# A change to a kernel

A Trainium2 kernel in Tile. Each change is traced through the code before it is run; then its result is given, and at the end why.

## The inputs

From the reference program:

~~~python
kernel_name = 'mk_conv_preact_d4_conv_nhwc192_1dd14b'
~~~

The reference program's inputs, by name, type and shape:

~~~text
x: float32 [8, 56, 56, 192]
L0_conv_p_w: float32 [576, 192]
L0_conv_p_b: float32 [576]
L0_conv_q_w: float32 [576, 192]
L0_conv_q_b: float32 [576]
L0_conv_v_w: float32 [576, 192]
L0_conv_v_b: float32 [576]
L0_conv_o_w: float32 [192, 576]
L0_conv_o_b: float32 [192]
L0_conv_slope: float32 [1, 576]
L0_conv_t1_w0: float32 [32, 1]
L0_conv_t1_b0: float32 [32]
L0_conv_t1_ws: float32 [3, 32, 32]
L0_conv_t1_bs: float32 [3, 32]
L0_conv_t1_wo: float32 [576, 32]
L0_conv_t1_bo: float32 [576]
L0_conv_t2_w0: float32 [32, 1]
L0_conv_t2_b0: float32 [32]
L0_conv_t2_ws: float32 [3, 32, 32]
L0_conv_t2_bs: float32 [3, 32]
L0_conv_t2_wo: float32 [576, 32]
L0_conv_t2_bo: float32 [576]
L1_conv_gamma: float32 [192]
L1_conv_beta: float32 [192]
L1_conv_w_qkv: float32 [192, 576]
L1_conv_b_qkv: float32 [576]
L1_conv_rel_table: float32 [169, 6]
L1_conv_w_proj: float32 [192, 192]
L1_conv_b_proj: float32 [192]
L1_conv_mask_matrix: float32 [64, 49, 49]
L2_conv_W_in: float32 [192, 384]
L2_conv_b_in: float32 [384]
L2_conv_conv_w: float32 [384, 1, 3, 3]
L2_conv_ln_g: float32 [384]
L2_conv_ln_b: float32 [384]
L2_conv_W_out: float32 [384, 192]
L2_conv_b_out: float32 [192]
L3_conv_dw_kernel: float32 [7, 7, 1, 192]
L3_conv_dw_bias: float32 [192]
L3_conv_ln_gamma: float32 [192]
L3_conv_ln_beta: float32 [192]
L3_conv_w0: float32 [192, 768]
L3_conv_b0: float32 [768]
L3_conv_w1: float32 [768, 192]
L3_conv_b1: float32 [192]
L3_conv_gamma: float32 [192]
~~~

## The kernel

This version passes the check below. Parts that the changes do not touch are left out, as marked.

~~~python
from contextlib import ExitStack
import numpy as np
import concourse.bass as bass
import concourse.tile as tile
from concourse import mybir
from concourse.masks import make_identity
from concourse._compat import with_exitstack
F32 = mybir.dt.float32
AF = mybir.ActivationFunctionType
ALU = mybir.AluOpType
AX = mybir.AxisListType
PSUM = bass.MemoryType.PSUM
# ... lines 13 to 19 stand in the diff
DCH = [(0, 128), (128, 128), (256, 128), (384, 128), (512, 64)]
NSUB = D1 // 64
PASSES = [((0, 1), (0, 1, 2, 3)), ((2, 3), (4, 5, 6, 7)), ((4,), (8,))]
# ... lines 23 to 28 stand in the diff
_CHANNELS = {
    "x": -1, "L0_conv_p_w": 1, "L0_conv_q_w": 1, "L0_conv_v_w": 1, "L0_conv_o_w": 0, "L0_conv_o_b": 0,
    "L1_conv_gamma": 0, "L1_conv_beta": 0, "L1_conv_w_qkv": 0, "L1_conv_w_proj": 1, "L1_conv_b_proj": 0,
    "L2_conv_W_in": 0, "L2_conv_W_out": 1, "L2_conv_b_out": 0,
    "L3_conv_dw_kernel": -1, "L3_conv_dw_bias": 0, "L3_conv_ln_gamma": 0, "L3_conv_ln_beta": 0,
# ... lines 34 to 36 left out
C2 = 384
EXP = 768
NPAIR = H // 2
NB = NPAIR + 3
WS = 64
QR = 56 * 64
OP = 2 * WS
BAND = 4 * OP
BL = BAND + OP
CG = 16
# ... lines 47 to 50 left out
NH = NT // 2
NTH = NH // TT
PH = NPAIR // 2
QT = [(h0, k, min(4, (28 - h0) // 2)) for h0 in range(0, 28, 8) for k in range(min(4, (28 - h0) // 2))]
QROW = {28 * s + h0 + nk * r + k: 28 * s + h0 + 2 * k + r for s in range(2) for h0, k, nk in QT for r in range(2)}
# ... lines 56 to 62 stand in the diff
VOFF = {}
NV = 0
for _n, _k in _VECS:
    VOFF[_n] = NV
    NV += _k
# ... lines 68 to 72 left out
def kernel_body(ctx: ExitStack, tc: tile.TileContext, a: dict, out: bass.AP):
    nc = tc.nc
    nimg = a["x"].shape[0]
    const = ctx.enter_context(tc.tile_pool(name="const", bufs=1))
    dram = ctx.enter_context(tc.tile_pool(name="dram", bufs=1, space=DRAM))
    def load_halves(pool, src, name):
        t = pool.tile([128, 3, NH], F32, name=name)
        for s in range(2):
            nc.sync.dma_start(
                t[64 * s:64 * s + 64], src.rearrange("(j p) n -> p j n", p=64)[:, :, s * NH:(s + 1) * NH]
            )
        return t
    def resident(name, eng=nc.sync, pool=const):
# ... lines 86 to 88 left out
    vecs = resident("vecs")
    gmath = resident("gmath")
    def vec(name, i=0, rows=128):
        o = VOFF[name] + i
        return vecs[0:rows, o:o + 1]
    ident = const.tile([128, 128], F32, name="ident")
    make_identity(nc, ident)
    eps5 = const.tile([128, 1], F32, name="eps5")
    nc.gpsimd.memset(eps5, 1e-5)
    eps6 = const.tile([128, 1], F32, name="eps6")
    nc.gpsimd.memset(eps6, 1e-6)
    lsb = const.tile([128, 3], F32, name="lsb")
# ... lines 101 to 126 left out
                ps = psum.tile([128, 512], F32, name=name, tag="mm", bufs=3)
# ... lines 128 to 146 left out
        for _ in steps:
# ... lines 148 to 151 left out
    def ln_var(st, nch, pool):
        P, _, n, _ = st.shape
        new = lambda name: pool.tile([P, 2, PH], F32, name=name)[:, :, 0:n]
# ... lines 155 to 162 left out
    def ln_rows(mean, var, eps, pool):
        P, _, n = var.shape
        new = lambda name: pool.tile([P, 2, PH], F32, name=name)[:, :, 0:n]
        rs, mr = new("ln_rs"), new("ln_mr")
        nc.scalar.activation(rs, var, AF.Sqrt, bias=eps[0:P])
# ... lines 168 to 172 left out
    def toeplitz_rows(psum, pool, rows):
# ... lines 174 to 200 left out
            nc.vector.tensor_scalar(h, pos, vec(m + "w0", 0, 32), vec(m + "b0", 0, 32), ALU.mult, ALU.add)
# ... lines 202 to 234 left out
        parts = [z[toep_row(0):].rearrange("(s k) n -> k s n", k=64) for z in (left, right)]
        def row(i, w0):
# ... lines 237 to 269 left out
        def add(g):
            bm = pool.tile([128, 3, 2, 2, 2, WN], F32, name="bmt", bufs=1)
            for h in range(HEADS):
                nc.vector.tensor_tensor(
                    bm[:, h % 3, h // 3], mks[g].rearrange("p (z y) m -> p y z m", z=2),
                    bt[:, h:h + 1].unsqueeze(1).to_broadcast([128, 2, 2, WN]), ALU.add,
                )
            nc.gpsimd.dma_start(bmask[g], bm.rearrange("p a b y z m -> p (a b y z m)"))
# ... lines 278 to 294 left out
        of = [psum.tile([128, 2, 512], F32, name=n, tag="qv")[:, 0, 0:1] for n in ("gh_m", )]
# ... lines 296 to 303 left out
        of.append(psum.tile([128, 2, 512], F32, name="gh_v", tag="qv")[:, 0, 0:1])
        nc.tensor.matmul(of[1], gmath, d, start=True, stop=True)
        nc.scalar.activation(sc, of[1], AF.Sqrt, bias=eps5)
# ... lines 307 to 379 left out
    def layer0_gate(g, o, x, xn, pool, psum, w_p, w_o, fresh):
        def project(t, u):
            c = 2 * g + u
            ps = psum.tile([128, 2, 512], F32, name="pj", bufs=1)
            for j in range(3):
                for s in range(2):
                    nc.tensor.matmul(
                        ps[:, s, 0:TT], w_p[64 * s:64 * s + 64, j, 128 * c:128 * c + 128],
                        xn[64 * s:64 * s + 64, j, bass.ts(t, TT)], start=(j == 0), stop=(j == 2),
                    )
            return ps
        def silu(u, ps, pp):
            nc.scalar.activation(pp[:, u], ps[:, :, 0:TT], AF.Silu, bias=vec("p_b", 2 * g + u))
        def turn(t, s, pp):
# ... lines 394 to 398 left out
            xs = pp[:, :, s].rearrange("p u (i w) -> p u i w", i=7)
            ot = ot.rearrange("p i (u w) -> p u i w", u=2)[:, :, 0:7, 0:W]
            nc.vector.tensor_tensor(xs, xs, ot, ALU.mult)
        def out(t, j, pp):
# ... lines 403 to 409 left out
            xs = x[:, j, bass.ts(t, TT)]
# ... lines 411 to 414 left out
        new = lambda: pool.tile([128, 2, 2, TT], F32, name="pp", bufs=1)
# ... lines 416 to 436 left out
    def layer0_gate_last(o, x, xn, pool, psum, w_p, w_o):
        c = 4
        d0, M = DCH[c]
        for t in range(0, NTH, 2):
# ... lines 441 to 459 left out
            for j in range(3):
                if j == 0:
                    ys = [psum.tile([128, TT], F32, name="y") for _ in range(2)]
                else:
                    both = psum.tile([128, 2, 512], F32, name="yl", tag=("pj", "ot")[j - 1], bufs=1)
# ... lines 465 to 471 left out
                if j == 0:
                    for u in range(2):
                        xs = x[:, j, bass.ts(t + u, TT)]
                        nc.vector.tensor_tensor(xs, xs, ys[u], ALU.add)
                else:
                    xs = x[:, j, t * TT:(t + 2) * TT].rearrange("p (u n) -> p u n", u=2)
# ... lines 478 to 481 left out
    def layer0_mix(pool, raws, psum, ops, w_p, w_o, loaded):
# ... lines 483 to 533 left out
        for _ in range(2):
# ... lines 535 to 539 left out
        for b in range(nimg):
            for p, (chunks, subs) in enumerate(PASSES):
# ... lines 542 to 552 left out
                if p == 2 and b + 1 < nimg:
                    x.append(load(b + 1))
                for i, at in enumerate(range(0, 64 // nu * len(subs), 8)):
                    layer0_products(ops[n % 2], nu, lcs[n], rcs[n])
                    part = 64 * (nu - 1) + W
                    if p < 2:
                        nc.scalar.copy(os[p][0:part, at:at + 8], ops[n % 2][0:part])
                    else:
                        nc.scalar.copy(
# ... lines 562 to 572 left out
                    elif p or i in (4, 5, 6, 7, 8, 9, 11, 12, 14):
# ... lines 574 to 583 left out
    def layer1_weights(pool, psum):
        w_qkv = resident("w_qkv", nc.gpsimd, pool)
        w_proj = resident("w_proj", nc.gpsimd, pool)
        ones2 = pool.tile([128, 128], F32, name="ones2", bufs=1)
        nc.gpsimd.memset(ones2, 0.0)
# ... lines 589 to 620 stand in the diff
            ps = psum.tile([128, 2, 512], F32, name="wmean", tag="qv")[:, 0, 0:C]
            for j in range(3):
                nc.tensor.matmul(ps, ones2, w_qkv[:, j, cs], start=(j == 0), stop=(j == 2))
            nc.vector.tensor_tensor(
                w_qkv[:, :, cs], w_qkv[:, :, cs], ps.unsqueeze(1).to_broadcast([128, 3, C]), ALU.subtract
            )
        nc.gpsimd.dma_start(wgd, w_qkv)
    def rolled(dram_image, tile_image, g, store, queues=(nc.sync,)):
        d = dram_image.rearrange("(j p) (h w) -> p j h w", p=64, w=W)
        g0 = 7 * g
        for s, rows in ((0, ((g0, g0 + 7),)), (1, ((21, 25), (25, 28)) if g == 3 else ((g0, g0 + 7),))):
            for h0, h1 in rows:
# ... lines 633 to 638 left out
    def in_slots(xr, at):
        v = xr[:, at:at + GW]
        dims = [list(d) for d in v.ap]
        return bass.AP(v.tensor, v.offset, [dims[0], [PW, 4], [64, 2], [1, WN]])
    def in_pairs(z):
        return z.rearrange("p (k z t) -> p k z t", z=2, t=WN)
    def layer1_norm(b, x, pool, psum, consts, first=False):
        ones32, sel = consts[4:]
        xr = pool.tile([128, XR], F32, name="xr")
        blocks = xr[:, 0:12 * GW].rearrange("p (g j n) -> p g j n", j=3, g=4)
        pads = xr[:, 0:12 * GW].rearrange("p (a n) -> p a n", n=PW)
        nc.gpsimd.memset(pads[:, :, WN:64], 0.0)
        nc.gpsimd.memset(xr[:, 12 * GW:], 0.0)
        rs = pool.tile([128, TT], F32, name="rs1", bufs=1)
        msq = pool.tile([128, TT], F32, name="msq", bufs=1)
        yield xr
        sc, sh = scsh1[:, 0, b:b + 1], scsh1[:, 1, b:b + 1]
        def windows(g):
            xg = x[:, :, 7 * g:7 * g + 7]
            copies = []
            for j in range(3):
                for z, nw in ((0, 4), (1, 3)):
                    dst = blocks[:, g, j].rearrange("p (k n) -> p k n", n=PW)[:, 0:nw, 64 * z:64 * z + WN]
                    src = xg[:, j, :, 3 + 28 * z:3 + 28 * z + 7 * nw].rearrange("p i (w j) -> p w i j", j=7)
# ... lines 663 to 673 left out
        def squares(g, sq):
            for z in range(2):
                src = blocks[:, g].rearrange("p c (k n) -> p c k n", n=PW)[:, :, :, 64 * z:64 * z + WN]
# ... lines 677 to 687 left out
        def scaled(g):
            bp = psum.tile([128, 512], F32, name="rstd", tag="mm", bufs=3)[:, 0:TT]
            nc.tensor.matmul(bp, sel[32 * g:32 * g + 32], rs[32 * g:32 * g + 32], start=True, stop=True)
            for z in range(2):
                xs = blocks[:, g].rearrange("p c (k n) -> p c k n", n=PW)[:, :, :, 64 * z:64 * z + WN]
                by = bp[:, 4 * WN * z:4 * WN * (z + 1)].rearrange("p (k t) -> p k t", t=WN)
                by = by.unsqueeze(1).to_broadcast([128, 3, 4, WN])
                nc.vector.tensor_tensor(xs, xs, by, ALU.mult)
        for g0, n in ((0, 1), (1, 1), (2, 2)) if first else ((0, 2), (2, 2)):
            sqs = []
            for g in range(g0, g0 + n):
                yield from windows(g)
                sqs.append(pool.tile([128, 2, 3, 4 * WN], F32, name="sq", bufs=2))
                yield from squares(g, sqs[-1])
            ps = psum.tile([128, 512], F32, name="stat", tag="mm", bufs=3)
            for j in range(3):
                for k in range(n):
                    nc.tensor.matmul(
                        in_pairs(ps[32 * k:32 * k + 32, 0:TT]), ones32, in_slots(xr, (3 * (g0 + k) + j) * GW),
# ... lines 707 to 712 left out
            rows = slice(64, 64 + 32 * n)
            for z in range(2):
                src = in_pairs(ps[0:32 * n, 0:TT])[:, :, z]
                nc.scalar.activation(
                    msq[rows, 4 * WN * z:4 * WN * (z + 1)].rearrange("p (k t) -> p k t", t=WN), src, AF.Square
                )
            to = slice(32 * g0, 32 * (g0 + n))
            nc.vector.tensor_tensor(rs[to], ps[rows, 0:TT], msq[rows], ALU.subtract)
            yield
            if first:
                yield from finish(to)
# ... lines 724 to 726 left out
        if first:
            return
        yield from finish(slice(0, 128))
        for g in range(4):
            scaled(g)
# ... lines 732 to 772 stand in the diff
            for y, hh, r, p, z in np.ndindex(2, 2, 3, 2, 2):
                at = WN * (2 * (2 * y + p) + z)
                nc.tensor.matmul(
                    S[64 * p:64 * p + WN, 8 * r + 4 * hh + 2 * y + z, 0:WN],
                    qk[s][32 * r:32 * r + 32, 0, hh, at:at + WN], qk[s][32 * r:32 * r + 32, 1, hh, at:at + WN],
                    start=True, stop=True,
                )
            ev = es[g % 2][s][:, :, 0:WN]
            nc.vector.tensor_tensor(ev, S[:, :, 0:WN], bm, ALU.add)
            mx = pool.tile([128, 24], F32, name="mx")
            nc.vector.tensor_reduce(mx, ev, AX.X, ALU.max)
            nc.gpsimd.tensor_tensor(ev, ev, mx.unsqueeze(2).to_broadcast([128, 24, WN]), ALU.subtract)
        def exponents(s):
            ev = es[g % 2][s][:, :, 0:WN]
            nc.scalar.activation(ev, ev, AF.Exp)
        def shares(s):
            ev = es[g % 2][s][:, :, 0:WN]
            sm = pool.tile([128, 24], F32, name="sm")
            nc.vector.tensor_reduce(sm, ev, AX.X, ALU.add)
            nc.vector.reciprocal(sm, sm)
# ... lines 793 to 805 stand in the diff
            for k in range(4):
                at = 8 * i + 2 * k
                nc.tensor.transpose(
                    tp[:, 128 * k:128 * k + 128], e[:, at:at + 2].rearrange("p a b -> p (a b)"), ident
                )
            dst = et[:, 4 * i:4 * i + 4].rearrange("p a b -> p (a b)")
            if i % 2 == 0:
                nc.scalar.copy(dst, tp)
            else:
# ... lines 815 to 849 stand in the diff
            T=[lambda s=s, i=i: turn(s, i) for s in range(2) for i in range(3)],
            P=[lambda s=s: mix(s) for s in range(2)], R=[lambda j=j: project(j) for j in range(3)],
        ), [lambda j=j: statistics(j) for j in range(3)]
    def layer2_image(b, xpool, queue):
        x = xpool.tile([128, 3, R2, W], F32, name="x2")
        nc.gpsimd.memset(x[0:64, :, 0], 0.0)
        nc.gpsimd.memset(x[64:128, :, R2 - 3:R2], 0.0)
        src = x2[b].rearrange("(j p) (h w) -> p j h w", p=64, w=W)
        queue.dma_start(x[0:64, :, 1:R2], src[:, :, 0:R2 - 1])
        queue.dma_start(x[64:128, :, 0:R2 - 3], src[:, :, R2 - 1:H])
        return x
    def layer2_scale(b, x, pool):
# ... lines 862 to 864 left out
        tc.keep_in_program_order(nc.vector.tensor_scalar(xn[:, :, :, 0:W], x, sc, sh, ALU.mult, ALU.add))
# ... lines 866 to 868 left out
    def layer2_in(b, xn, pool, psum, w_in, b_in, halfway):
        pt = pool.tile([128, C2, P2], F32, name="pt")
        nh = R2 // 2
        for i in range(nh):
            ns = 2 if i + nh < P2 else 1
            ps = psum.tile([128, 2, 512], F32, name="pin")
            for j in range(3):
                for s in range(ns):
                    nc.tensor.matmul(
                        ps[:, s, 0:C2], xn[64 * s:64 * s + 64, j, 2 * i:2 * i + 2].rearrange("p h w -> p (h w)"),
# ... lines 879 to 882 left out
            dst = bass.AP(pt.tensor, pt.offset + i, [dims[0], [nh, ns], [P2, C2]])
            nc.vector.tensor_tensor(dst, ps[:, 0:ns, 0:C2], b_in[:, v, 0:ns], ALU.add)
# ... lines 885 to 889 left out
        nc.sync.dma_start(pd[b][:, n:C2], pt[:, n:C2])
    def layer2_mix(first):
        band = a["band2"]
        with ExitStack() as st:
# ... lines 894 to 896 left out
            NG = nimg * NPAIR
# ... lines 898 to 901 left out
            def load(g):
                cs = slice(g * CG2, (g + 1) * CG2)
                wt = pool.tile([128, CG2, 256], F32, name="wt2")
                src = bass.AP(band.tensor, band.offset + g * CG2 * BL2, [[1, 128], [BL2, CG2], [1, 256]])
# ... lines 906 to 913 left out
            def front(c4, wt, zc):
                ps = psum.tile([128, 2, 512], F32, name="cv2")
                for i in range(4):
                    dst = ps[:, i // 2, NG * (i % 2):NG * (i % 2 + 1)].rearrange("p (b n) -> p b n", n=NPAIR)
# ... lines 918 to 922 left out
                loc, rows, sums = (
# ... lines 924 to 939 left out
            def back(c4, yc, loc, sums):
# ... lines 941 to 948 left out
                for i in range(2):
                    src = ps[:, i, 0:2 * NG].rearrange("p (c b n) -> p b c n", c=2, n=NPAIR)
                    dst = yc[:, :, c4 + 2 * i:c4 + 2 * i + 2]
# ... lines 952 to 984 left out
    def layer2_turned(k, s, yt, y, psum):
        nn = min(4, PH - 4 * k)
        for m in range(3):
# ... lines 988 to 990 left out
            nc.scalar.activation(
                y[:, m, s, 0:2 * W * nn], tp[:, 0:nn].rearrange("p i n -> p (i n)"), AF.Identity,
                bias=vec("be2", m), scale=vec("g2", m),
            )
    def layer2_out(k, j, y, x, psum, w_out):
        n0 = 4 * k
        nt = 2 * W * min(4, PH - n0)
        ps = psum.tile([128, 512], F32, name="po2")
# ... lines 999 to 1004 left out
        xs = x[:, j, 2 * W * n0:2 * W * n0 + nt]
        nc.vector.scalar_tensor_tensor(xs, ps[:, 0:nt], vec("b_out", j), xs, ALU.add, ALU.add)
    def layer3_in(b, x, zp, pool, psum):
# ... lines 1008 to 1026 left out
        for j in range(3):
# ... lines 1028 to 1030 left out
            for m0 in range(0, PH + 1, 4):
# ... lines 1032 to 1040 left out
                dst = zt[:, :, 1 + m0:1 + m0 + n2]
                dst = bass.AP(dst.tensor, dst.offset, [list(dst.ap[0]), [1, n2], [PH, 2], [NB, 64]])
# ... lines 1043 to 1047 left out
    def convolve(first, dwb):
        band = a["band"]
        with ExitStack() as st:
            pool = st.enter_context(tc.tile_pool(reuse_waits="tile", name="cv", bufs=2))
            psum = st.enter_context(tc.tile_pool(reuse_waits="tile", name="cvp", bufs=3, space=PSUM))
            for g in range(C // CG):
                cs = slice(g * CG, g * CG + CG)
                wt = pool.tile([OP, CG, BAND], F32, name="wt")
                src = bass.AP(band.tensor, band.offset + g * CG * BL, [[1, OP], [BL, CG], [1, BAND]])
# ... lines 1057 to 1064 left out
                for c4 in range(0, CG, 4):
                    ps = psum.tile([OP, 2, 512], F32, name="cps")
                    for i in range(4):
                        dst = ps[:, i // 2, 256 * (i % 2):256 * (i % 2) + nimg * NPAIR]
# ... lines 1069 to 1074 left out
                    for j in range(2):
                        src = ps[:, j].rearrange("p (i z) -> p i z", i=2)[:, :, 0:nimg * NPAIR]
                        src = src.rearrange("p i (b n) -> p b i n", n=NPAIR)
                        dst = yc[:, :, c4 + 2 * j:c4 + 2 * j + 2]
# ... lines 1079 to 1096 left out
    def layer3_norm(yl, pool, psum, dwb):
# ... lines 1098 to 1101 left out
        if not first:
# ... lines 1103 to 1107 left out
            rows = ln_var(in_halves(st), C, pool)
# ... lines 1109 to 1121 left out
        for i0 in range(0, PH + 4, 4):
# ... lines 1123 to 1129 left out
            if ready is not None:
                i1 = i0 - 4
                ni = min(4, PH - i1)
                for j in range(3):
# ... lines 1134 to 1138 left out
                    src = tp[:, 0:ni].rearrange("p i (s w) -> p i s w", s=2)
                    dims = [list(z) for z in src.ap]
                    src = bass.AP(
                        src.tensor, src.offset + OP - 1,
                        [dims[0], dims[1], [-dims[2][0], 2], [-dims[3][0], W]],
                    )
                    dst = y[:, j, 2 * W * i1:2 * W * (i1 + ni)].rearrange("p (i s w) -> p i s w", s=2, w=W)
                    nc.scalar.activation(dst, src, AF.Identity, bias=vec("be3", j), scale=vec("g3", j))
            ready = following
    def layer3_out(b, y, x, pool, psum, between):
        for t in range(NTH):
            ts = bass.ts(t, TT)
            hid = pool.tile([128, 6, 2, TT], F32, name="hid")
            for m in range(6):
                ps = psum.tile([128, 2, 512], F32, name="ph")
                for j in range(3):
                    for s in range(2):
                        nc.tensor.matmul(
                            ps[:, s, 0:TT], w0[64 * s:64 * s + 64, j, m * 128:(m + 1) * 128],
                            y[64 * s:64 * s + 64, j, ts], start=(j == 0), stop=(j == 2),
                        )
                nc.scalar.activation(hid[:, m], ps[:, :, 0:TT], AF.Gelu, bias=vec("b0", m))
                if m % 2:
                    between()
            for j in range(3):
                ps = psum.tile([128, TT], F32, name="po3")
                for m in range(6):
                    for s in range(2):
                        nc.tensor.matmul(
                            ps[64 * s:64 * s + 64], w1[:, m, 64 * j:64 * j + 64], hid[:, m, s],
# ... lines 1169 to 1171 left out
                nc.scalar.activation(z, ps, AF.Identity, bias=lsb[:, j:j + 1], scale=vec("ls", j))
                xs = x[:, j, ts]
                nc.vector.tensor_tensor(xs, xs, z, ALU.add)
            for s in range(2):
                o0 = s * NH + t * TT
                nc.sync.dma_start(
                    out[b].rearrange("(j p) n -> p j n", p=64)[:, :, o0:o0 + TT], x[64 * s:64 * s + 64, :, ts]
# ... lines 1179 to 1185 stand in the diff
        pool = st.enter_context(tc.tile_pool(reuse_waits="tile", name="qv", bufs=2))
        psum = st.enter_context(tc.tile_pool(reuse_waits="tile", name="qvp", bufs=4, space=PSUM))
        w_qv = resident("w_qv", nc.scalar, pool)
        b_qv = pool.tile([2 * W, 2, D1], F32, name="b_qv", bufs=1)
        nc.scalar.dma_start(b_qv.rearrange("p a d -> p (a d)"), a["b_qv"].partition_broadcast(2 * W))
        tz = st.enter_context(tc.tile_pool(reuse_waits="tile", name="tz", bufs=2))
        x = layer0_load(0, pool)
        rows, masks = [], []
        coefs, bias = toeplitz_rows(psum, tz, rows), build_bias_mask(psum, tz, masks)
# ... lines 1195 to 1199 left out
        next(bias)
        run(layer0_in(0, x, pool, psum))
        def pop(todo, n=1):
            for _ in range(min(n, len(todo))):
                todo.pop(0)()
        for b in range(nimg):
            between = {i: [lambda i=i: pop(rows, 1 if i % 4 else 0)] for i in range(2 * PH)}
            if b == 0:
                for i in range(2 * PH):
                    between[i].append(lambda: next(coefs, None))
            elif b == 1:
                between[13].append(lambda: next(bias, None))
                between[25].append(lambda: pop(masks))
            elif b == 2:
                for i in range(6):
                    between[4 * i + 1].append(lambda: next(centred, None))
            if b:
                between[19].append(lambda: pop(masks))
            ahead = iter(())
            if b + 1 < nimg:
                following = layer0_load(b + 1, pool)
                ahead = layer0_in(b + 1, following, pool, psum)
                for i in range(7, 2 * PH):
                    between[i].append(lambda: next(ahead, None))
# ... lines 1224 to 1228 left out
    with ExitStack() as st:
        pool = st.enter_context(tc.tile_pool(reuse_waits="tile", name="mix", bufs=2))
        psum = st.enter_context(tc.tile_pool(reuse_waits="tile", name="mixp", bufs=2, space=PSUM))
# ... lines 1232 to 1237 left out
        def loaded():
            raws.close()
            xpool = images.enter_context(tc.tile_pool(reuse_waits="tile", name="l1x", bufs=3, side="right"))
            x.append(xpool)
            for _ in range(-nimg % 3):
                xpool.tile([128, 3, H // 2, W], F32, name="x1")
            x.append(layer1_image(xpool))
# ... lines 1245 to 1250 left out
    with ExitStack() as st:
        pool = st.enter_context(tc.tile_pool(reuse_waits="tile", name="l1", bufs=2))
        psum = st.enter_context(tc.tile_pool(reuse_waits="tile", name="l1p", bufs=1, space=PSUM))
        wg = pool.tile([128, 3, 3 * C], F32, name="wg", bufs=1)
        nc.scalar.dma_start(wg, wgd)
        w_proj = resident("w_proj", nc.scalar, pool)
        ones32 = pool.tile([128, 32], F32, name="ones32", bufs=1)
        sel = pool.tile([128, 128], F32, name="sel", bufs=1)
        nc.scalar.dma_start(sel, a["sel"])
        nc.vector.memset(ones32, 0.0)
        for s in range(2):
            nc.vector.memset(ones32[64 * s:64 * s + 64, 16 * s:16 * s + 16], 1.0 / C)
        consts = (wg, bq, w_proj, bpr, ones32, sel)
        xpool = x.pop(0)
        own = layer1_norm(0, x[0], pool, psum, consts, True)
        xr = [next(own)]
        S = psum.tile([128, 24, 64], F32, name="S")
        es = [[pool.tile([128, 24, 64], F32, name=f"e{k}{s}", bufs=1) for s in range(2)] for k in range(2)]
        for _ in range(11):
            next(own)
        nc.vector.memset(S, 0.0)
        for e in es[0] + es[1]:
            nc.gpsimd.memset(e, 0.0)
        if nimg > 1:
            x.append(layer1_image(xpool))
# ... lines 1276 to 1287 stand in the diff
        last = slice(nimg - 1, nimg)
        gn, stats = [], []
        for b in range(nimg):
            gn.append(pool.tile([128, 3, NTH, 6], F32, name="gh_st"))
            steps = iter(())
            if b + 1 < nimg:
                steps = layer1_norm(b + 1, x[b + 1], pool, psum, consts)
                xr.append(next(steps))
            for g in range(4):
                if g == 1 and b + 2 < nimg:
                    x.append(layer1_image(xpool))
# ... lines 1299 to 1301 left out
                if g == 1 and b == 0:
                    run(gn_finish(mv1[:, last], scsh1[:, 0, last], scsh1[:, 1, last], pool, psum, "mm"))
                if g == 1 and b:
                    gn_aggregate(gn[b - 1], mv2[:, b - 1])
                if g == 1 and b == nimg - 1:
                    run(gn_finish(mv2[:, 0:b], scsh2[:, 0, 0:b], scsh2[:, 1, 0:b], pool, psum, "mm"))
                if g == 3:
                    run(steps)
                parts, now = layer1_mix(g, x[b], values, pool, psum, es, consts, gn[b])
                parts.update(softmax, G=stats)
                if g < 3 or b + 1 < nimg:
                    values, of_next, softmax = layer1_scores((g + 1) % 4, xr[b + (g == 3)], pool, psum, S, es, consts)
                    parts.update(of_next)
                for kind in plan:
                    if kind == "N":
                        next(steps, None)
                    elif parts.get(kind):
                        parts[kind].pop(0)()
# ... lines 1320 to 1328 left out
        psum = st.enter_context(tc.tile_pool(reuse_waits="tile", name="l2ip", bufs=4, space=PSUM))
# ... lines 1330 to 1342 left out
    with ExitStack() as st:
# ... lines 1344 to 1347 left out
        psum = st.enter_context(tc.tile_pool(reuse_waits="tile", name="l2op", bufs=2, space=PSUM))
# ... lines 1349 to 1356 left out
        rows, own, steps, ready, y = [None], stat(), iter(()), None, None
# ... lines 1358 to 1398 left out
    with ExitStack() as st:
        lpool = st.enter_context(tc.tile_pool(reuse_waits="tile", name="l3y", bufs=2, side="right"))
        dwb = lpool.tile([OP, C], F32, name="dwb", bufs=1)
        nc.gpsimd.dma_start(dwb, a["dw_b"].partition_broadcast(OP))
        yl = [lpool.tile([OP, C, NPAIR], F32, name="yl")]
        convolve(yl[0], dwb)
        pool = st.enter_context(tc.tile_pool(reuse_waits="tile", name="l3o", bufs=2))
        psum = st.enter_context(tc.tile_pool(reuse_waits="tile", name="l3op", bufs=2, space=PSUM))
        w0 = resident("w0", nc.gpsimd, pool)
        w1 = resident("w1", nc.gpsimd, pool)
        x = [layer3_image(0, pool)]
        if nimg > 1:
            yl.append(layer3_load(1, lpool))
# ... lines 1412 to 1418 left out
        for b in range(nimg):
            if b + 2 < nimg:
                yl.append(layer3_load(b + 2, lpool))
            if b + 1 < nimg:
                steps = layer3_norm(yl[b + 1], pool, psum, dwb)
                y.append(next(steps))
                x.append(layer3_image(b + 1, pool))
            layer3_out(b, y[b], x[b], pool, psum, between)
            run(steps)
def _lay_out(inp):
    f = {k: np.asarray(v) for k, v in inp.items()}
    for k, axis in _CHANNELS.items():
        f[k] = f[k].take(CPERM, axis)
    def cols(v, p, n):
        o = np.zeros((128, n), np.float32)
        v = np.concatenate([v, np.zeros(p * n - v.size, np.float32)])
        o[:p] = v.reshape(n, p).T
        return o
    def both(v):
# ... lines 1438 to 1450 stand in the diff
    }
    for i in (1, 2):
        v[f"m{i}_w0"] = cols(l0(f"t{i}_w0").reshape(-1), 32, 1)
        v[f"m{i}_b0"] = cols(l0(f"t{i}_b0"), 32, 1)
        v[f"m{i}_bs"] = cols(l0(f"t{i}_bs").reshape(-1), 32, 3)
    band = np.zeros((C, BL), np.float32)
    for i in range(7):
        band[:, 124 + WS * i:131 + WS * i] = l3("dw_kernel")[i, :, 0].T
    band2 = np.zeros((C2, BL2), np.float32)
    for i in range(3):
        band2[:, 126 + 64 * i:129 + 64 * i] = l2("conv_w")[:, 0, i]
    at = 127 - (64 * np.arange(2)[:, None] + np.arange(W))
    eye, near = np.eye(W), 0.6 ** np.abs(np.arange(W)[:, None] - np.arange(W))
    ema = np.zeros((128, 2, 2, W))
    for r in range(2):
        for s in range(2):
            ema[at[r], 0, s] = (1.1 * eye + 0.1 * near) if r == s else -eye / 6.0
            ema[at[r], 1, s] = 0.1 * 0.6 ** (1 - s if r else s) * eye
    b_in = np.zeros((2, 64, 3, 2, C2), np.float32)
    b_in[:, 0:W] = l2("b_in")
# ... lines 1471 to 1477 stand in the diff
    sel[:, 0, 0, 0] = sel[:, 1, 0, 1] = 1.0
    sel = sel.reshape(128, 128)
    twice = lambda w: np.tile(w.reshape((3, 64) + w.shape[1:]).swapaxes(0, 1), (2,) + (1,) * w.ndim)
    group = np.arange(128) % 64 // 2
    rows = [h0 + nk * r + k for h0, k, nk in QT for r in range(2)]
    gmath = np.where(group[:, None] == group, 0.25, 0.0).astype(np.float32)
    return {k: np.ascontiguousarray(z) for k, z in {
        "band": band, "dw_b": l3("dw_bias"),
        "x": f["x"].reshape(-1, 2, NH, 3, 64).transpose(0, 1, 4, 3, 2).reshape(-1, 128, 3, NH),
        "xq": f["x"].reshape(-1, 2, H // 2, W, 3, 64)[:, :, rows].transpose(0, 1, 5, 4, 2, 3).reshape(-1, 128, 3, NH),
        "vecs": np.concatenate([v[n] for n, _ in _VECS], axis=1),
        "pos": np.broadcast_to(np.where(lag >= 0, lag, -56 - lag), (32, 111)).astype(np.float32),
        "rev49": np.eye(WN, dtype=np.float32)[::-1],
        "gmath": gmath,
        "w_p": twice(l0("p_w").T), "w_qv": twice(np.stack([l0("q_w").T[:, DPERM], l0("v_w").T[:, DPERM]], axis=1)),
        "b_qv": np.concatenate([l0("q_b")[DPERM], l0("v_b")[DPERM]]),
# ... lines 1494 to 1500 stand in the diff
        "w0": twice(l3("w0")), "w1": blocks(l3("w1")),
    }.items()}
def kernel(**inputs):
    import concourse.bacc as _bacc
# ... lines 1505 to 1508 left out
    for name, v in laid.items():
        arrays[f"in_{name}_dram"] = v
        args[name] = nc.dram_tensor(f"in_{name}_dram", v.shape, F32, kind="ExternalInput").ap()
    out = nc.dram_tensor("out_0_dram", (B, C, NT), F32, kind="ExternalOutput").ap()
# ... lines 1513 to 1515 left out
    got = np.asarray(r.results[0]["out_0_dram"])
    return np.ascontiguousarray(got.transpose(0, 2, 1)[:, :, np.argsort(CPERM)]).reshape(B, H, W, C)
~~~

## The check

Each version is built for the chip and then run in the instruction-level simulator with its race detector on. The run must end, and the outputs must be finite and agree with the reference within bounds. A version can fail by a data race, a semaphore race, a deadlock, NaN or inf, wrong values, a read of memory that it has not written, or a refusal by the build. The simulator fills memory that was never written with NaN and refuses most reads of bytes that still belong to an earlier tile. Tile gives a tile its slot at its first write; tiles of one tag take their slots in the order in which the code first writes them, while other ready work may be reordered; a deadlock over slots is found when the kernel is built. The race detector takes semaphore waits and drains, with what follows from them, as order. Queue order serves between TensorE's matmuls and transposes, except in the row-tile case below; on another engine it does not order a compute instruction's write after an earlier compute instruction's read, whatever the distance. It also counts as data races, when nothing orders them, two engines on one PSUM bank and 32-partition quadrant, reads included; two matmuls from different row tiles of one tiling mode into one bank and quadrant; and two Pool instructions in which different Q7 cores both read or both write the same 16 partitions, the cores being counted from each operand's start partition. A wait on an engine's compute instruction covers its earlier compute instructions. Most reads of SBUF or PSUM bytes last written under another tensor's name are refused, padding included.

## Change 1, to the kernel above

~~~diff
--- before.py
+++ after.py
@@ -13,7 +13,6 @@
 DRAM = bass.MemoryType.DRAM
 B, H, W, C = 8, 56, 56, 192
 NT = H * W
-HC = 96
 TT = 392
 NTT = NT // TT
 D1 = 576
@@ -23,6 +22,7 @@
 DPERM = [128 * c + 32 * (s % 4) + i for cs, ss in PASSES[:2] for s in ss for c in cs for i in range(32)]
 DPERM += range(512, D1)
 HEADS, HD, WN = 6, 32, 49
+MOVES = (((0, 96, 0, 0), (96, 128, 64, 1)), ((96, 128, 64, 1), (0, 96, 0, 0)), ((0, 64, 0, 1), (64, 128, 0, 1)))
 PW, GW = 64 + WN, 4 * (64 + WN)
 XR = 12 * GW + 64 - WN
 CPERM = [6 * (q // 2) + 2 * j + q % 2 for j in range(3) for q in range(64)]
@@ -56,7 +56,7 @@
 _VECS = [
     ("p_b", 5), ("slope", 5), ("bo1", 5), ("bo2", 5), ("o_b", 3),
     ("m1_w0", 1), ("m1_b0", 1), ("m1_bs", 3), ("m2_w0", 1), ("m2_b0", 1), ("m2_bs", 3),
-    ("g1", 3), ("be1", 3), ("bq", 2), ("bv", 2), ("bpr", 3),
+    ("g1", 3), ("be1", 3), ("bq", 3), ("bv", 2), ("bpr", 3),
     ("g2", 3), ("be2", 3), ("b_out", 3),
     ("g3", 3), ("be3", 3), ("b0", 6), ("b1", 3), ("ls", 3),
 ]
@@ -589,32 +589,33 @@
         for s in range(2):
             nc.gpsimd.memset(ones2[64 * s:64 * s + 64, 64 * s:64 * s + 64], 1.0 / C)
         yield
-        bv = pool.tile([HC, 2], F32, name="bv", bufs=1)
-        for which, t in ((0, bq), (2, bv)):
+        bv = pool.tile([128, 2], F32, name="bv", bufs=1)
+        for name, t, parts in (("bq", bq, ((0, 128), (128, 128), (256, 128))), ("bv", bv, ((384, 128), (512, 64)))):
             ps = psum.tile([128, 2, 512], F32, name="bias", tag="qv")[:, 0]
-            for m in range(2):
-                c0 = which * C + HC * m
+            o = VOFF[name]
+            for m, (c0, n) in enumerate(parts):
                 for j in range(3):
                     nc.tensor.matmul(
-                        ps[0:HC, m:m + 1], w_qkv[0:64, j, c0:c0 + HC], vec("be1", j, 64), start=(j == 0), stop=(j == 2)
-                    )
-            o = VOFF["bq" if which == 0 else "bv"]
-            nc.vector.tensor_tensor(t, ps[0:HC, 0:2], vecs[0:HC, o:o + 2], ALU.add)
+                        ps[0:n, m:m + 1], w_qkv[0:64, j, c0:c0 + n], vec("be1", j, 64), start=(j == 0), stop=(j == 2)
+                    )
+                nc.vector.tensor_tensor(t[0:n, m:m + 1], ps[0:n, m:m + 1], vecs[0:n, o + m:o + m + 1], ALU.add)
         nc.vector.tensor_scalar(bq, bq, HD ** -0.5, None, ALU.mult)
         yield
         ps = psum.tile([128, 2, 512], F32, name="bias", tag="qv")[:, 0]
         for s in range(2):
             for j in range(3):
-                for m in range(2):
+                for m, n in enumerate((128, 64)):
                     nc.tensor.matmul(
-                        ps[64 * s:64 * s + 64, j:j + 1], w_proj[:, m, 64 * j:64 * j + 64], bv[:, m:m + 1],
+                        ps[64 * s:64 * s + 64, j:j + 1], w_proj[0:n, m, 64 * j:64 * j + 64], bv[0:n, m:m + 1],
                         start=(m == 0), stop=(m == 1),
                     )
         o = VOFF["bpr"]
         nc.vector.tensor_tensor(bpr, ps[:, 0:3], vecs[:, o:o + 3], ALU.add)
         for j in range(3):
             nc.vector.tensor_scalar(w_qkv[:, j], w_qkv[:, j], vec("g1", j), None, ALU.mult)
-        nc.vector.tensor_scalar(w_qkv[:, :, 0:C], w_qkv[:, :, 0:C], HD ** -0.5, None, ALU.mult)
+        for c0, n in ((0, 96), (224, 96)):
+            cs = slice(c0, c0 + n)
+            nc.vector.tensor_scalar(w_qkv[:, :, cs], w_qkv[:, :, cs], HD ** -0.5, None, ALU.mult)
         for which in range(3):
             yield
             cs = slice(which * C, (which + 1) * C)
@@ -732,41 +733,34 @@
             yield
     def layer1_scores(g, xr, pool, psum, S, es, consts):
         wg, bq = consts[0:2]
-        qk = [pool.tile([HC, 2, 2, TT], F32, name=f"qk{s}", bufs=1) for s in range(2)]
+        qk = [pool.tile([96, 2, 2, TT], F32, name=f"qk{s}", bufs=1) for s in range(2)]
         v = [pool.tile([128, 4, C], F32, name=f"v{s}") for s in range(2)]
-        def project(which, m):
-            ps = [psum.tile([128, 512], F32, name="qk_ps", tag="mm", bufs=3)[0:HC, 0:TT] for s in range(2)]
-            c0 = which * C + m * HC
+        def project(m):
+            ps = [psum.tile([128, 512], F32, name="qk_ps", tag="mm", bufs=3)[:, 0:TT] for s in range(2)]
             for j in range(3):
                 for s in range(2):
                     nc.tensor.matmul(
-                        in_pairs(ps[s]), wg[64 * s:64 * s + 64, j, c0:c0 + HC],
+                        in_pairs(ps[s]), wg[64 * s:64 * s + 64, j, 128 * m:128 * m + 128],
                         in_slots(xr[64 * s:64 * s + 64], (3 * g + j) * GW), start=(j == 0), stop=(j == 2),
                     )
             for s in range(2):
-                if which == 0:
-                    nc.scalar.activation(qk[s][:, 0, m], ps[s], AF.Identity, bias=bq[:, m:m + 1])
-                elif s == 0:
-                    nc.scalar.copy(qk[s][:, 1, m], ps[s])
-                else:
-                    nc.vector.tensor_copy(qk[s][:, 1, m], ps[s])
-        def values(k0):
-            ps = [psum.tile([128, 512], F32, name="v_ps", tag="mm", bufs=3)[:, 0:2 * C] for s in range(2)]
-            for k in range(2):
-                for j in range(3):
-                    for s in range(2):
-                        t0 = (3 * g + j) * GW + PW * (k0 + k)
-                        nc.tensor.matmul(
-                            ps[s][:, C * k:C * k + C], xr[64 * s:64 * s + 64, t0:t0 + 128],
-                            wg[64 * s:64 * s + 64, j, 2 * C:3 * C], start=(j == 0), stop=(j == 2),
-                        )
-            for s in range(2):
-                dst = v[s][:, k0:k0 + 2].rearrange("p w c -> p (w c)")
-                if s == 0:
-                    nc.scalar.copy(dst, ps[s])
-                else:
-                    nc.vector.tensor_copy(dst, ps[s])
-        mxs = [None, None]
+                for i, (p0, p1, to, slot) in enumerate(MOVES[m]):
+                    dst, src = qk[s][to:to + p1 - p0, i, slot], ps[s][p0:p1]
+                    if i == 0:
+                        nc.scalar.activation(dst, src, AF.Identity, bias=bq[p0:p1, m:m + 1])
+                    else:
+                        nc.vector.tensor_copy(dst, src)
+        def values(k):
+            ps = [psum.tile([128, 512], F32, name="v_ps", tag="mm", bufs=3)[:, 0:C] for s in range(2)]
+            for j in range(3):
+                for s in range(2):
+                    t0 = (3 * g + j) * GW + PW * k
+                    nc.tensor.matmul(
+                        ps[s], xr[64 * s:64 * s + 64, t0:t0 + 128], wg[64 * s:64 * s + 64, j, 2 * C:3 * C],
+                        start=(j == 0), stop=(j == 2),
+                    )
+            nc.scalar.copy(v[0][:, k], ps[0])
+            nc.vector.tensor_copy(v[1][:, k], ps[1])
         def scores(s):
             bm = pool.tile([128, 24, WN], F32, name="bm")
             nc.sync.dma_start(bm.rearrange("p a b -> p (a b)"), bmask[4 * s + g])
@@ -793,13 +787,12 @@
             nc.gpsimd.tensor_tensor(ev, ev, sm.unsqueeze(2).to_broadcast([128, 24, WN]), ALU.mult)
         each = lambda f: [lambda s=s: f(s) for s in range(2)]
         return v, dict(
-            Q=[lambda which=which, m=m: project(which, m) for which in range(2) for m in range(2)],
-            V=[lambda k0=k0: values(k0) for k0 in (0, 2)], E=each(scores),
+            Q=[lambda m=m: project(m) for m in range(3)], V=[lambda k=k: values(k) for k in range(4)], E=each(scores),
         ), dict(X=each(exponents), Y=each(shares))
     def layer1_mix(g, x, v, pool, psum, es, consts, st):
         w_proj, bpr = consts[2:4]
         ets = [pool.tile([128, 12, 128], F32, name="et") for _ in range(2)]
-        oa = [pool.tile([HC, 2, TT], F32, name=f"oa{s}", bufs=1) for s in range(2)]
+        oa = [pool.tile([128, 3, 4 * WN], F32, name=f"oa{s}", bufs=1) for s in range(2)]
         def turn(s, i):
             e, et = es[g % 2][s], ets[s]
             tp = psum.tile([128, 512], F32, name="et_ps", tag="et", bufs=2)
@@ -815,35 +808,41 @@
                 nc.vector.tensor_copy(dst, tp)
         def mix(s):
             et = ets[s]
-            po = [psum.tile([128, 512], F32, name="po", tag="et", bufs=2)[0:HC, 0:TT] for _ in range(2)]
-            for y, p, hh, r, z in np.ndindex(2, 2, 2, 3, 2):
+            po = [psum.tile([128, 512], F32, name="po", tag="et", bufs=2) for _ in range(2)]
+            for y, p, h, z in np.ndindex(2, 2, HEADS, 2):
                 k = 2 * y + p
+                row, col = (HD * h, 0) if h < 4 else (64 * z + HD * (h - 4), 4 * WN)
                 nc.tensor.matmul(
-                    po[z][32 * r:32 * r + 32, 4 * WN * hh + WN * k:4 * WN * hh + WN * k + WN],
-                    v[s][64 * z:64 * z + WN, k, HC * hh + HD * r:HC * hh + HD * r + HD],
-                    et[64 * z:64 * z + WN, 4 * r + 2 * hh + y, 64 * p:64 * p + WN],
+                    po[z][row:row + HD, col + WN * k:col + WN * k + WN],
+                    v[s][64 * z:64 * z + WN, k, HD * h:HD * h + HD],
+                    et[64 * z:64 * z + WN, 4 * (h % 3) + 2 * (h // 3) + y, 64 * p:64 * p + WN],
                     start=True, stop=True,
                 )
             for z in range(2):
-                dst = oa[s][:, :, 4 * WN * z:4 * WN * (z + 1)]
-                src = po[z].rearrange("p (m n) -> p m n", m=2)
-                if z == 0:
-                    nc.scalar.copy(dst, src)
-                else:
-                    nc.vector.tensor_copy(dst, src)
+                copy, rows = (nc.scalar.copy, nc.vector.tensor_copy)[z], slice(64 * z, 64 * z + 64)
+                copy(oa[s][:, z], po[z][:, 0:4 * WN])
+                copy(oa[s][rows, 2], po[z][rows, 4 * WN:8 * WN])
+        by_row = lambda z: z.rearrange("p (w i j) -> p i w j", i=7, j=7)
         def project(j):
-            ps = psum.tile([128, 512], F32, name="pr", tag="mm", bufs=3)[:, 0:TT]
-            for m in range(2):
+            out = []
+            for z, (tag, bufs) in enumerate((("mm", 3), ("et", 2))):
+                out.append(psum.tile([128, 512], F32, name=f"pr{z}", tag=tag, bufs=bufs)[:, 0:4 * WN])
                 for s in range(2):
                     nc.tensor.matmul(
-                        ps[64 * s:64 * s + 64].rearrange("p (i w j) -> p i w j", i=7, j=7),
-                        w_proj[:, m, 64 * j:64 * j + 64],
-                        oa[s][:, m].rearrange("p (w i j) -> p i w j", i=7, j=7), start=(m == 0), stop=(m == 1),
-                    )
-            rows = ps.rearrange("p (i w) -> p i w", w=W)
-            for w0, w1, c0 in ((0, 53, 3), (53, 56, 0)):
+                        out[z][64 * s:64 * s + 64].rearrange("p (i w j) -> p i w j", i=7, j=7),
+                        w_proj[:, 0, 64 * j:64 * j + 64], by_row(oa[s][:, z]), start=True, stop=False,
+                    )
+            for z in range(2):
+                rows = slice(64 * z, 64 * z + 64)
+                for s in range(2):
+                    nc.tensor.matmul(
+                        out[z][64 * s:64 * s + 64].rearrange("p (i w j) -> p i w j", i=7, j=7),
+                        w_proj[rows, 1, 64 * j:64 * j + 64], by_row(oa[s][rows, 2]), start=False, stop=True,
+                    )
+            for z, w0, w1, c0 in ((0, 0, 28, 3), (1, 0, 25, 31), (1, 25, 28, 0)):
                 xs = x[:, j, 7 * g:7 * g + 7, c0:c0 + w1 - w0]
-                nc.vector.scalar_tensor_tensor(xs, rows[:, :, w0:w1], bpr[:, j:j + 1], xs, ALU.add, ALU.add)
+                src = out[z].rearrange("p (i w) -> p i w", w=28)[:, :, w0:w1]
+                nc.vector.scalar_tensor_tensor(xs, src, bpr[:, j:j + 1], xs, ALU.add, ALU.add)
         def statistics(j):
             nc.vector.bn_stats(st[:, j, g], x[:, j, 7 * g:7 * g + 7].rearrange("p h w -> p (h w)"))
         return dict(
@@ -1179,7 +1178,7 @@
                 )
     scsh, scsh1, scsh2 = (const.tile([128, 2, nimg], F32, name=n) for n in ("scsh", "scsh1", "scsh2"))
     mv1, mv2 = (const.tile([128, nimg, 2], F32, name=n) for n in ("mv1", "mv2"))
-    bq, bpr = (const.tile([p, n], F32, name=z) for p, n, z in ((HC, 2, "bq"), (128, 3, "bpr")))
+    bq, bpr = (const.tile([p, n], F32, name=z) for p, n, z in ((128, 3, "bq"), (128, 3, "bpr")))
     raws = ExitStack()
     blocks = raws.enter_context(tc.tile_pool(reuse_waits="tile", name="raws", bufs=2, side="right"))
     with ExitStack() as st:
@@ -1276,12 +1275,12 @@
             for g in range(4):
                 rolled(x1[1], x[1], g, False)
         values, ahead, softmax = layer1_scores(0, xr[0], pool, psum, S, es, consts)
-        for kind in "QVQVQQEE":
+        for kind in "QVVQVVQEE":
             ahead[kind].pop(0)()
             for _ in range(4):
                 next(own, None)
         run(own)
-        plan = "X Q Y V X G Q Y N T T T N Q N P N G V N N T T T N G N N P N Q N R N E N R G E N R".split()
+        plan = "X Q Y V X G V Q Y N T T T N V N P N G N N T T T N Q N P N G V N E N R N R G E N R".split()
         st.enter_context(tc.manual_schedule(
             engines={mybir.EngineType.PE, mybir.EngineType.Activation, mybir.EngineType.DVE, mybir.EngineType.Pool}
         ))
@@ -1438,13 +1437,14 @@
         return np.tile(v.reshape(3, 64).T, (2, 1))
     l0 = lambda n: f["L0_conv_" + n]
     l1 = lambda n: f["L1_conv_" + n]
+    heads = np.r_[0:96, 352:384, 192:288, 160:192, 96:160, 288:352, 384:576]
     l2 = lambda n: f["L2_conv_" + n]
     l3 = lambda n: f["L3_conv_" + n]
     v = {
         "p_b": cols(np.concatenate([l0("p_b"), l0("p_b")[512:]]), 128, 5), "slope": cols(l0("slope").reshape(-1)[DPERM], 128, 5),
         "bo1": cols(l0("t1_bo")[DPERM], 128, 5), "bo2": cols(l0("t2_bo")[DPERM], 128, 5), "o_b": both(l0("o_b")),
         "g1": both(l1("gamma")), "be1": both(l1("beta")),
-        "bq": cols(l1("b_qkv")[0:C], HC, 2), "bv": cols(l1("b_qkv")[2 * C:], HC, 2), "bpr": both(l1("b_proj")),
+        "bq": cols(l1("b_qkv")[heads][0:C2], 128, 3), "bv": cols(l1("b_qkv")[2 * C:], 128, 2), "bpr": both(l1("b_proj")),
         "g2": cols(l2("ln_g"), 128, 3), "be2": cols(l2("ln_b"), 128, 3), "b_out": both(l2("b_out")),
         "g3": both(l3("ln_gamma")), "be3": both(l3("ln_beta")),
         "b0": cols(l3("b0"), 128, 6), "b1": both(l3("b1")), "ls": both(l3("gamma")),
@@ -1471,7 +1471,8 @@
     b_in[0, :, 0, 0] = 0.0
     b_in[1, :, 2, 1] = 0.0
     lag = np.arange(111) - 55
-    halves = lambda w: w.reshape(2, HC, -1).transpose(1, 0, 2)
+    w_proj = l1("w_proj")
+    w_proj = np.stack([w_proj[0:128], np.tile(w_proj[128:C], (2, 1))], axis=1)
     blocks = lambda w: w.reshape(-1, 128, w.shape[-1]).transpose(1, 0, 2)
     w_o = np.concatenate([l0("o_w").T, l0("o_w").T[512:]])
     sel = np.zeros((4, 2, 16, 2, 64), np.float32)
@@ -1494,7 +1495,7 @@
         "w_o": blocks(w_o),
         "wsT": np.stack([l0("t1_ws"), l0("t2_ws")]).transpose(3, 0, 1, 2),
         "woT": np.stack([l0("t1_wo").T[:, DPERM], l0("t2_wo").T[:, DPERM]], axis=1),
-        "w_qkv": twice(l1("w_qkv")), "w_proj": halves(l1("w_proj")), "sel": sel,
+        "w_qkv": twice(l1("w_qkv")[:, heads]), "w_proj": w_proj, "sel": sel,
         "rel": l1("rel_table")[::-1].T, "mask": l1("mask_matrix"),
         "w_in": twice(l2("W_in")), "b_in": b_in.reshape(128, 3, 2, C2), "band2": band2,
         "ema": ema.reshape(128, 2, 2 * W).astype(np.float32), "w_out": blocks(l2("W_out")),
~~~

### Trace

1. Hunks in order.
- `HC` removed; `MOVES` added; `bq` in `_VECS` grows to 3 columns.
- `layer1_weights`: `bv` is [128, 2], biases come in 128-wide parts, the q scale covers columns (0, 96) and (224, 96).
- `layer1_scores`: `project(m)` writes 128 PSUM partitions on tag `mm` and evacuates by `MOVES[m]` with ScalarE and VectorE; `values(k)` handles one window pair.
- `layer1_mix`: `oa` is [128, 3, 196]; `po` on tag `et` is repacked; `project(j)` uses `pr0` (`mm`) and `pr1` (`et`).
- `bq` const is [128, 3]; the prologue string and `plan` change.
- Host: `heads` permutation, new `bq`, `bv`, `w_proj` layouts.

2. Column map. `heads` gives new columns 0:96 = q heads 0-2, 96:128 = old 352:384 (k head 5), 128:224 = k heads 0-2, 224:256 = q head 5, 256:320 = q heads 3-4, 320:384 = k heads 3-4. The scale loop covers 0:96 and 224:320, exactly the q columns. `cs` in the mean subtraction is per column, so the permutation does not disturb it.

3. `MOVES` by hand, with `qk[s][to:…, i, slot]`.
- m=0: i=0, rows 0:96 go to [0:96, 0, 0] (q 0-2); i=1, rows 96:128 go to [64:96, 1, 1] (k 5).
- m=1: i=0, rows 96:128 go to [64:96, 0, 1] (q 5, bias `bq[96:128, 1]`); i=1, rows 0:96 go to [0:96, 1, 0] (k 0-2).
- m=2: i=0, rows 0:64 go to [0:64, 0, 1] (q 3-4); i=1, rows 64:128 go to [0:64, 1, 1] (k 3-4).
`scores` reads head 3·hh + r at rows 32r, slot hh. All four (which, hh) blocks are fully written and hold the right head.

4. Do ScalarE and VectorE collide on `ps[s]`? Both now read one bank. The Trainium skill, "PSUM — Partial Sum Buffer", states that two engines collide only on the same bank and 32-partition quadrant, reads included. For m=0 ScalarE reads quadrants 0-2 and VectorE quadrant 3. For m=1 the roles swap. For m=2 it is 0-1 against 2-3. Every split falls on a quadrant edge, so no quadrant is shared.

5. Operand legality in those moves. Sources start at 0, 64 or 96 and destinations at 0 or 64, with 32, 64 or 96 partitions. The ScalarE move for m=1 reads rows 96:128 and `bq[96:128]`, both from the same start, and writes rows 64:96. The VectorE copy for m=2 shifts 64 partitions from 64 to 0. Each start is a quadrant base, and each copy has a single input. The Trainium skill does not say whether such a shift has further limits.

6. Biases. For `bq`, parts m=0..2 each write `ps[0:128, m]` with `start=(j == 0)` and are read at once into `t[0:n, m]`. A later start clears only bits in that bank, and earlier columns are finished. The k rows of `bq` are computed but never used as a bias. For `bv`, m=1 writes `bv[0:64, 1]` only, and the reader is `bv[0:n, m:m + 1]` with n=64. Rows 64:128 of that column are never read. `cols(…, 128, 2)` pads 192 values to 256. In the `bpr` group m=0 has K=128 and m=1 has K=64 from partition 0, different tiling modes in queue order; `w_proj[0:64, 1]` holds rows 128:192, matching `bv[0:64, 1]`.

7. `values(k)`: `ps[s]` is [128, 192], s=0 and s=1 are row tiles 0 and 64, each in its own `mm` tile. `t0` for k=0..3 equals the old `PW * (k0 + k)`. ScalarE reads `ps[0]` and VectorE `ps[1]`, separate banks.

8. `mix(s)`. For h<4 the output is `po[z][32h:32h+32, 49k:49k+49]`. For h=4,5 it is rows 64z + 32(h−4), columns 196 + 49k, ending at 392 ≤ 512. The row tile is 64z and the bank is `po[z]`, so each row tile keeps its own bank. The `et` index 4·(h%3) + 2·(h//3) + y equals the old 4r + 2hh + y, and the `v` column 32h equals 96hh + 32r. The copies read `po[z][:, 0:196]`, fully written by h=0..3, and `po[z][64z:64z+64, 196:392]`, written by h=4,5. One engine serves each bank. `oa[s][:, 0]`, `[:, 1]` and both halves of `[:, 2]` are written.

9. `project(j)` in the mix. Issue order: `pr0` s=0, s=1 with start, `pr1` s=0, s=1 with start, then the four closing matmuls. Does the s=1 start clear the bits of s=0? The Trainium skill, "PSUM — Partial Sum Buffer", limits the cleared region to the quadrants written; s=0 owns quadrants 0-1 and s=1 owns 2-3, so both groups stay open. The closing matmuls use row tile 0 into `pr0` and row tile 64 into `pr1`, two banks, so no two row tiles of the K=64 mode meet. The K=128 openers belong to another mode. `w_proj[64:128, 1]` is the tiled copy of rows 128:192, matching `oa[s][64:128, 2]`.

10. Column scatter. The old code sent w 0:53 to x 3:56 and w 53:56 to x 0:3, with z=0 at w 0:28. The new triples give 0:28 to 3:31, z=1 0:25 to 31:56, z=1 25:28 to 0:3. Since 28 + 25 = 53, the map is unchanged; 7 × 28 = 196.

11. Plan counts. Q stands at positions 1, 7, 25 (3 of 3); V at 3, 6, 14, 30 (4 of 4); T 6, P 2, E 2, R 3, G 3, X 2, Y 2. The first E (32) follows the last Q, and R (34, 36, 40) follows both P (16, 27). T for s=1 (21-23) precedes the second P. The prologue "QVVQVVQEE" has 3 Q, 4 V, 2 E. The N count is now 11; `run(steps)` at g=3 precedes the scores that read the next `xr`, so the norm is finished either way.

12. Buffer reuse. `qk` has bufs=1: Q of the next group writes after the previous group's E in program order. `v{s}` has two slots: V at position 3 writes the next group's `v` while P reads the current one, and the slot it takes was last read by the previous group's P.

13. Slots on `et` (2) and `mm` (3). `pr1` is taken at R; both `po` tiles are freed by copies issued earlier, and `pr1` is freed by its VectorE adds, which depend on nothing later. The next T takes its slot after that. On `mm`, Q and V need two, R now one plus one `et`; `stat` could be held across a yield inside lines 707-712 or `finish`, which are left out. One held tile plus two still fits 3. The bank total stays S 3 + mm 3 + et 2 = 8, as `pr1` names an existing tag with `bufs=2`.

14. SBUF. `oa` grows from 2·392·4 = 3136 to 3·196·4 = 2352 bytes, a shrink; `qk` is unchanged; `w_proj` stays 2·192 wide.

15. Forecast. Layout, values, written bytes and slot counts all close. The riskiest new access is ScalarE and VectorE reading one `qk_ps` bank, closed by the quadrant-aligned ranges in `MOVES`; next is the K=64 accumulation in `project(j)`, closed by `out[z]` pairing each row tile with its own bank. A residual risk is a build refusal of the partition-shifted moves. The version is expected to pass.

Verdict before the run: it passes the check (chance of passing: 77 in 100).

### Result

The version passed the check. It also gave the right result on a Trainium2 chip.

## Why change 1 passed

A near version failed with a data race:

~~~text
PsumBankConflict: PSUM bank conflict (core 0): PE WRITE(pr_17811) and the earlier PE WRITE(pr_17811) both use PSUM bank 4, partitions 0-31, and nothing orders them: the earlier instruction is PE instruction #10798 and engine PE is only synchronized with PE instructions through #10744. PSUM collision: two Tensor Engine matmuls from different row tiles (stationary operands at SBUF partitions 0 and 64, tiling mode 64x64) write the same PSUM bank quadrant (partitions 0-63 and 0-63) without ordering. The PE array runs different row tiles of one tiling mode concurrently; on trn2 this is NRT error 1004 (PSUM_COLLISION) at 4 or more fp32 columns per matmul and silently wrong sums at 1-2 columns.
[cut]
~~~

From that version to this one (the hunks that bear on the fault; one other is left out):

~~~diff
--- before.py
+++ after.py
@@ -823,55 +823,30 @@
                 copy(oa[s][:, z], po[z][:, 0:4 * WN])
                 copy(oa[s][rows, 2], po[z][rows, 4 * WN:8 * WN])
-        def update(j, rows, w, c):
-            xs = x[:, j, 7 * g:7 * g + 7, c:c + w]
-            nc.vector.scalar_tensor_tensor(xs, rows, bpr[:, j:j + 1], xs, ALU.add, ALU.add)
-        by_row = lambda v: v.rearrange("p (w i j) -> p i w j", i=7, j=7)
-        wide = lambda ps: ps[:, 0:TT].rearrange("p (i w j) -> p i w j", i=7, j=7)
-        half = lambda ps: ps[:, 0:4 * WN].rearrange("p (i w j) -> p i w j", i=7, j=7)
-        new = lambda: psum.tile([128, 512], F32, name="pr", tag="mm", bufs=3)
-        pr = []
-        def rest(j, z, out):
-            for s in range(2):
-                rows = slice(64 * z, 64 * z + 64)
-                nc.tensor.matmul(
-                    out[64 * s:64 * s + 64], w_proj[rows, 1, 64 * j:64 * j + 64], by_row(oa[s][rows, 2]),
-                    start=False, stop=True,
-                )
-        def add(j):
-            rows = pr[j][:, 0:TT].rearrange("p (i w) -> p i w", w=W)
-            update(j, rows[:, :, 0:53], 53, 3)
-            update(j, rows[:, :, 53:56], 3, 0)
-        def project_two():
-            for j in range(2):
-                pr.append(new())
+        by_row = lambda z: z.rearrange("p (w i j) -> p i w j", i=7, j=7)
+        def project(j):
+            out = []
+            for z, (tag, bufs) in enumerate((("mm", 3), ("et", 2))):
+                out.append(psum.tile([128, 512], F32, name=f"pr{z}", tag=tag, bufs=bufs)[:, 0:4 * WN])
                 for s in range(2):
                     nc.tensor.matmul(
-                        wide(pr[j])[64 * s:64 * s + 64], w_proj[:, 0, 64 * j:64 * j + 64],
-                        by_row(oa[s][:, 0:2].rearrange("p z n -> p (z n)")), start=True, stop=False,
-                    )
-            for zs in ((0, 1), (1, 0)):
-                for j, z in enumerate(zs):
-                    rest(j, z, wide(pr[j])[:, :, 4 * z:4 * z + 4])
-            add(0)
-        def project_one():
-            add(1)
-            ps = [new() for _ in range(2)]
+                        out[z][64 * s:64 * s + 64].rearrange("p (i w j) -> p i w j", i=7, j=7),
+                        w_proj[:, 0, 64 * j:64 * j + 64], by_row(oa[s][:, z]), start=True, stop=False,
+                    )
             for z in range(2):
+                rows = slice(64 * z, 64 * z + 64)
                 for s in range(2):
                     nc.tensor.matmul(
-                        half(ps[z])[64 * s:64 * s + 64], w_proj[:, 0, 128:192], by_row(oa[s][:, z]),
-                        start=True, stop=False,
-                    )
-            for z in range(2):
-                rest(2, z, half(ps[z]))
-            rows = [p[:, 0:4 * WN].rearrange("p (i w) -> p i w", w=28) for p in ps]
-            update(2, rows[0], 28, 3)
-            update(2, rows[1][:, :, 0:25], 25, 31)
-            update(2, rows[1][:, :, 25:28], 3, 0)
+                        out[z][64 * s:64 * s + 64].rearrange("p (i w j) -> p i w j", i=7, j=7),
+                        w_proj[rows, 1, 64 * j:64 * j + 64], by_row(oa[s][rows, 2]), start=False, stop=True,
+                    )
+            for z, w0, w1, c0 in ((0, 0, 28, 3), (1, 0, 25, 31), (1, 25, 28, 0)):
+                xs = x[:, j, 7 * g:7 * g + 7, c0:c0 + w1 - w0]
+                src = out[z].rearrange("p (i w) -> p i w", w=28)[:, :, w0:w1]
+                nc.vector.scalar_tensor_tensor(xs, src, bpr[:, j:j + 1], xs, ALU.add, ALU.add)
         def statistics(j):
             nc.vector.bn_stats(st[:, j, g], x[:, j, 7 * g:7 * g + 7].rearrange("p h w -> p (h w)"))
         return dict(
             T=[lambda s=s, i=i: turn(s, i) for s in range(2) for i in range(3)],
-            P=[lambda s=s: mix(s) for s in range(2)], R=[project_two, project_one],
+            P=[lambda s=s: mix(s) for s in range(2)], R=[lambda j=j: project(j) for j in range(3)],
         ), [lambda j=j: statistics(j) for j in range(3)]
     def layer2_image(b, xpool, queue):
~~~

The weakest place is the closing half of the mix's `project(j)`. Heads 4 and 5 sit in `oa[s][rows, 2]` with `rows = slice(64 * z, 64 * z + 64)`, so these K=64 matmuls are row tile 0 for z=0 and row tile 64 for z=1. The rule stands in the message and in the Trainium skill, "PSUM — Partial Sum Buffer", which agree: unordered matmuls from different row tiles of one tiling mode may not write the same bank and quadrant.

In the near version `project_two` gave each `pr[j]` all 392 columns. `for zs in ((0, 1), (1, 0))` then called `rest` as (j, z) = (0, 0), (1, 1), (0, 1), (1, 0), so each tile received both row tiles on partitions `64 * s:64 * s + 64`. Disjoint columns and the matmuls in between order nothing. That is the message: two PE writes to `pr_17811`, bank 4, stationary operands at partitions 0 and 64, mode 64x64, partitions 0-63. The tile is likely `pr[0]`.

This version allocates `pr{z}` per z, on `("mm", 3)` and `("et", 2)`, and writes only `out[z]` from row tile 64z, so each bank sees one 64x64 row tile. The K=128 openers are another mode. `mix` does the same with `po[z]`.

The trace in hindsight. Step 9 decided it: "row tile 0 into `pr0` and row tile 64 into `pr1`, two banks".

Step 11 has two counts wrong. "G 3": the plan has 4, for three statistics per group, and `elif parts.get(kind)` skips a G that finds its list empty. "N count is now 11": 13. The orderings it drew still hold. Step 14 says that `oa` "grows", though its own figures, 3136 to 2352 bytes, are a shrink, as it then says.

Step 13 rested on left-out lines; the build found no slot deadlock. Step 5's doubt is settled: the partition-shifted moves built and were right on the chip.

To carry over. When a change splits a contraction so that K=64 matmuls take their operands from partitions 0 and 64, list for each PSUM tile which row tiles write it. Two row tiles of one mode on one bank and quadrant collide even at disjoint columns when nothing orders them.
